# A change to a kernel

A Trainium2 kernel in raw Bass. Each change is traced through the code before it is run; then its result is given, and at the end why.

## The inputs

From the reference program:

~~~python
kernel_name = 'mk_adaln_d2_jaxref_r4_5eec66'
~~~

The reference program's inputs, by name, type and shape:

~~~text
L0_attn_x: float32 [16, 512, 256]
L0_attn_W_ret: float32 [256, 256]
L0_attn_b_ret: float32 [256]
L0_attn_ln1_scale: float32 [256]
L0_attn_ln1_bias: float32 [256]
L0_attn_W1: float32 [256, 1024]
L0_attn_b1: float32 [1024]
L0_attn_W2: float32 [1024, 256]
L0_attn_b2: float32 [256]
L0_attn_ln2_scale: float32 [256]
L0_attn_ln2_bias: float32 [256]
L0_ffn_W_r: float32 [256, 256]
L0_ffn_W_k: float32 [256, 256]
L0_ffn_W_v: float32 [256, 256]
L0_ffn_mu_r: float32 [256]
L0_ffn_mu_k: float32 [256]
L0_c: float32 [16, 256]
L0_wmod: float32 [256, 1536]
L1_attn_w_qkv: float32 [256, 768]
L1_attn_w_out: float32 [256, 256]
L1_ffn_Wq: float32 [256, 256]
L1_ffn_bq: float32 [256]
L1_ffn_Wk: float32 [256, 256]
L1_ffn_bk: float32 [256]
L1_ffn_Wv: float32 [256, 256]
L1_ffn_bv: float32 [256]
L1_ffn_Wo: float32 [256, 256]
L1_ffn_bo: float32 [256]
L1_ffn_router_w: float32 [256, 1]
L1_ffn_router_b: float32 [1]
L1_ffn_W1: float32 [4, 256, 1024]
L1_ffn_b1: float32 [4, 1024]
L1_ffn_W2: float32 [4, 1024, 256]
L1_ffn_b2: float32 [4, 256]
L1_ffn_ln1_g: float32 [256]
L1_ffn_ln1_b: float32 [256]
L1_ffn_ln2_g: float32 [256]
L1_ffn_ln2_b: float32 [256]
L1_c: float32 [16, 256]
L1_wmod: float32 [256, 1536]
~~~

## The kernel

This version passes the check below. Parts that the changes do not touch are left out, as marked.

~~~python
import concourse.bass as bass
from concourse import mybir
from concourse.alu_op_type import AluOpType as ALU
from contextlib import ExitStack
F32 = mybir.dt.float32
BF16 = mybir.dt.bfloat16
ACT = mybir.ActivationFunctionType
AX = mybir.AxisListType
P = 128
C = 256
CB = C // P
T = 512
J = T // P
FF = 1024
FB = FF // P
# ... lines 16 to 20 left out
RING = 4
# ... lines 22 to 31 left out
MROWS = ((0, GA), (0, GB), (1, GA), (1, GB), (1, CBM), (1, SB))
# ... lines 33 to 39 left out
def setup_phase(nc, k, d):
    with ExitStack() as ctx:
        sb = lambda n, s, t=F32: ctx.enter_context(nc.sbuf_tensor("set_" + n, s, t))
        sem = lambda n: nc.alloc_semaphore("set_" + n)
        B = k.B
# ... lines 45 to 55 left out
        cols_done, step, rows_done, stored = sem("cols_done"), sem("step"), sem("rows_done"), sem("stored")
        block = ctx.enter_context(nc.Block())
        @block.sync
        def _(sp):
# ... lines 60 to 67 left out
            sp.dma_start(k.mrows_dram.rearrange("r b c -> b r c"), rowmod[:]).then_inc(stored, 16)
# ... lines 69 to 90 left out
        def _(dve):
# ... lines 92 to 104 left out
            def follow(instruction):
                steps[0] += 1
                instruction.then_inc(step, 1)
                dve.wait_ge(step, steps[0])
# ... lines 109 to 118 left out
class Norm:
# ... lines 120 to 129 left out
    def moments(self, nc, dve, tile, b):
# ... lines 131 to 138 left out
    def rsqrt(self, nc, k, pool, b):
        pool.wait_ge(self.mv_ready, b + 1)
        nc.gpsimd.tensor_tensor(self.ve[:], self.mv[:, :, 1], k.eps[:], ALU.add).then_inc(self.ve_ready, 1)
        pool.wait_ge(self.ve_ready, b + 1)
        nc.gpsimd.tensor_tensor(self.rstd[:], self.ve[:], k.minus_half[:], ALU.pow).then_inc(self.rstd_ready, 1)
    def apply(self, nc, dve, out, tile, b):
        dve.wait_ge(self.rstd_ready, b + 1)
        for j in range(J):
            last = nc.vector.tensor_scalar(out[:, j, :], tile(j), self.mv[:, j, 0:1], self.rstd[:, j:j + 1],
                                           ALU.subtract, ALU.mult)
        return last
def to_channels(nc, k, out, z):
    for cb in range(CB):
# ... lines 152 to 154 left out
def retention_phase(nc, k, d):
    with ExitStack() as ctx:
        sb = lambda n, s, t=F32: ctx.enter_context(nc.sbuf_tensor("ret_" + n, s, t))
        sem = lambda n: nc.alloc_semaphore("ret_" + n)
        B = k.B
# ... lines 160 to 164 left out
        gate = sb("gate", [P, C])
# ... lines 166 to 169 left out
        hT = sb("hT", [P, CB, T])
# ... lines 171 to 177 left out
        ln0, ln1, ln2 = (Norm(nc, ctx, "ret_" + n) for n in ("ln0", "ln1", "ln2"))
        ps = lambda n, s: ctx.enter_context(nc.psum_tensor("ret_" + n, s, F32))
        psA = ps("psA", [P, 2, T])
# ... lines 181 to 183 left out
        weights, rows, x_loaded, gate_loaded = sem("weights"), sem("rows"), sem("x_loaded"), sem("gate_loaded")
        init, hbias_done = sem("init"), sem("hbias_done")
        z0_done, zT_done, hT_done, pre_done = sem("z0_done"), sem("zT_done"), sem("hT_done"), sem("pre_done")
        tanh_done, s_done, scan_done, tT_done = sem("tanh_done"), sem("s_done"), sem("scan_done"), sem("tT_done")
        tok_done, z1_done, z1T_done, h1T_done = sem("tok_done"), sem("z1_done"), sem("z1T_done"), sem("h1T_done")
        h1g_done, h1b_done, ffn1_done, gelu_done = sem("h1g_done"), sem("h1b_done"), sem("ffn1_done"), sem("gelu_done")
        y_done, t2_done, z2_done, gate_done = sem("y_done"), sem("t2_done"), sem("z2_done"), sem("gate_done")
        zg_done, out_done, x_done = sem("zg_done"), sem("out_done"), sem("x_done")
# ... lines 192 to 207 stand in the diff
                dve.wait_ge(x_loaded, 16 * b + 16)
                tile = lambda j: k.x[:, b * J + j, :]
                ln0.moments(nc, dve, tile, b)
                dve.wait_ge(zT_done, b)
                ln0.apply(nc, dve, z0, tile, b).then_inc(z0_done, 1)
            def retention(b):
# ... lines 214 to 219 left out
                nc.vector.scalar_tensor_tensor(tT[:], tT[:], 0.5, hT[:], ALU.mult, ALU.add).then_inc(tT_done, 1)
            def norm1(b):
                dve.wait_ge(tok_done, b + 1)
                tile = lambda j: psA[:, j // 2, (j % 2) * C:(j % 2 + 1) * C]
                ln1.moments(nc, dve, tile, b)
                dve.wait_ge(z1T_done, b)
                dve.wait_ge(h1b_done, b)
                ln1.apply(nc, dve, z1, tile, b).then_inc(z1_done, 1)
            def norm2(b):
# ... lines 229 to 234 left out
                ln2.moments(nc, dve, tile, b)
                ln2.apply(nc, dve, t2, tile, b).then_inc(z2_done, 1)
            def residual(b):
                dve.wait_ge(out_done, b + 1)
                xb = k.x[:, bass.ds(b * J, J), :]
                nc.vector.tensor_tensor(xb, xb, t2[:], ALU.add).then_inc(x_done, 1)
            dve.wait_ge(rows, 16 * len(rowb))
# ... lines 242 to 257 stand in the diff
        def _(pool):
            def add_bias(b):
                pool.wait_ge(z1_done, b + 1)
                pool.wait_ge(t2_done, b)
                nc.gpsimd.tensor_tensor(h1b[:], z1[:], over_tiles(rowb["ln1_scale"][:]), ALU.mult).then_inc(h1g_done, 1)
                pool.wait_ge(h1g_done, b + 1)
                nc.gpsimd.tensor_tensor(h1b[:], h1b[:], over_tiles(hbias[:]), ALU.add).then_inc(h1b_done, 1)
            def gates(b):
                pool.wait_ge(gate_loaded, 16 * b + 16)
                pool.wait_ge(out_done, b)
                nc.gpsimd.tensor_tensor(gate_scale[:], gate[:], rowb["ln2_scale"][:], ALU.mult)
                nc.gpsimd.tensor_tensor(gate_bias[:], gate[:], rowb["ln2_bias"][:], ALU.mult).then_inc(gate_done, 1)
            def scale_out(b):
                pool.wait_ge(z2_done, b + 1)
                pool.wait_ge(gate_done, b + 1)
                nc.gpsimd.tensor_tensor(t2[:], t2[:], over_tiles(gate_scale[:]), ALU.mult).then_inc(zg_done, 1)
# ... lines 274 to 290 stand in the diff
        @block.tensor
        def _(pe):
            def transpose_h(b):
                pe.wait_ge(z0_done, b + 1)
                pe.wait_ge(z1_done, b)
                to_channels(nc, k, psA, z0).then_inc(zT_done, 1)
            def retention_product(b):
                pe.wait_ge(hT_done, b + 1)
                pe.wait_ge(h1T_done, b)
                for db in range(CB):
                    for cb in range(CB):
                        last = nc.tensor.matmul(psB[:, db, :], w_ret[:, cb, db * P:(db + 1) * P], hT[:, cb, :],
                                                start=(cb == 0), stop=(cb == CB - 1))
                last.then_inc(pre_done, 1)
            def transpose_back(b):
                pe.wait_ge(tT_done, b + 1)
                for j in range(J):
                    for cb in range(CB):
                        last = nc.tensor.transpose(psA[:, j // 2, (j % 2) * C + cb * P:(j % 2) * C + (cb + 1) * P],
                                                   tT[:, cb, j * P:(j + 1) * P], k.ident[:])
                last.then_inc(tok_done, 1)
            def transpose_h1(b):
                pe.wait_ge(z1_done, b + 1)
                pe.wait_ge(tanh_done, b + 1)
                to_channels(nc, k, psB, z1).then_inc(z1T_done, 1)
            def hidden(b, blocks):
                for f in blocks:
# ... lines 318 to 324 left out
            def output(b, tiles):
                for j in tiles:
# ... lines 327 to 333 left out
            pe.wait_ge(weights, 48)
            transpose_h(0)
# ... lines 336 to 353 stand in the diff
        def _(act):
            def modulate(b):
                act.wait_ge(zT_done, b + 1)
                act.wait_ge(tT_done, b)
                for cb in range(CB):
                    last = nc.scalar.activation(hT[:, cb, :], psA[:, cb, :], ACT.Identity,
                                                scale=k.mod[:, 0, CA * CB + cb, bass.ds(b, 1)],
                                                bias=k.mod[:, 0, SA * CB + cb, bass.ds(b, 1)])
                last.then_inc(hT_done, 1)
            def sigmoid(b):
# ... lines 364 to 369 left out
                nc.scalar.activation(sT[:], sT[:], ACT.Copy, scale=0.5, bias=0.5).then_inc(s_done, 1)
            def scale_h1(b):
                act.wait_ge(z1T_done, b + 1)
                act.wait_ge(ffn1_done, FB * b)
                for cb in range(CB):
                    last = nc.scalar.activation(h1T[:, cb, :], psB[:, cb, :], ACT.Identity,
                                                scale=col(k, "ln1_scale", cb), bias=col(k, "ln1_bias", cb))
                last.then_inc(h1T_done, 1)
            def gelu(b, blocks):
                for f in blocks:
                    if f == 0:
                        act.wait_ge(y_done, J * b)
                    act.wait_ge(ffn1_done, FB * b + f + 1)
                    nc.scalar.activation(gT[:, f, :], psF[:, f % 2, :], ACT.Gelu_apprx_tanh,
                                         bias=col(k, "b1", f)).then_inc(gelu_done, 1)
            act.wait_ge(init, 1)
# ... lines 386 to 399 stand in the diff
        sb = lambda n, s, t=F32: ctx.enter_context(nc.sbuf_tensor("mix_" + n, s, t))
        sem = lambda n: nc.alloc_semaphore("mix_" + n)
        ps = lambda n, s: ctx.enter_context(nc.psum_tensor("mix_" + n, s, F32))
        B = k.B
        wr, wk, wv = sb("wr", [P, CB, C]), sb("wk", [P, CB, C]), sb("wv", [P, CB, C])
        gate = sb("gate", [P, C])
        z = sb("z", [P, J, C])
        hT = sb("hT", [P, CB, 1 + T])
# ... lines 408 to 412 left out
        ln = Norm(nc, ctx, "mix_ln")
        psA, psK = ps("psA", [P, CB, T]), ps("psK", [P, CB, T])
        psR, psV = ps("psR", [P, J, C]), ps("psV", [P, J, C])
        weights, gate_loaded, zero_done = sem("weights"), sem("gate_loaded"), sem("zero_done")
        z_done, zT_done, hT_done, d_done = sem("z_done"), sem("zT_done"), sem("hT_done"), sem("d_done")
        xk_done, xr_done, k_done, relu_done = sem("xk_done"), sem("xr_done"), sem("k_done"), sem("relu_done")
        sq_done, r_done, sig_done, rg_done = sem("sq_done"), sem("r_done"), sem("sig_done"), sem("rg_done")
        v_done, o_done, x_done = sem("v_done"), sem("o_done"), sem("x_done")
        block = ctx.enter_context(nc.Block())
        @block.sync
# ... lines 423 to 429 stand in the diff
        def _(dve):
            def norm(b):
                tile = lambda j: k.x[:, b * J + j, :]
                ln.moments(nc, dve, tile, b)
                dve.wait_ge(zT_done, b)
                ln.apply(nc, dve, z, tile, b).then_inc(z_done, 1)
            def mix(b):
                dve.wait_ge(hT_done, b + 1)
                now, before = hT[:, :, 1:1 + T], hT[:, :, 0:T]
# ... lines 439 to 441 left out
                for cb in range(CB):
                    last = nc.vector.scalar_tensor_tensor(xkT[:, cb, :], dT[:, cb, :], col(k, "mu_k", cb),
                                                          hT[:, cb, 0:T], ALU.mult, ALU.add)
                last.then_inc(xk_done, 1)
                dve.wait_ge(r_done, b)
                for cb in range(CB):
                    last = nc.vector.scalar_tensor_tensor(xrT[:, cb, :], dT[:, cb, :], col(k, "mu_r", cb),
                                                          hT[:, cb, 0:T], ALU.mult, ALU.add)
                last.then_inc(xr_done, 1)
            def output(b):
                dve.wait_ge(v_done, b + 1)
                dve.wait_ge(rg_done, b + 1)
                dve.wait_ge(x_done, b)
                nc.vector.tensor_tensor(o[:], psV[:], r[:], ALU.mult).then_inc(o_done, 1)
                dve.wait_ge(o_done, b + 1)
                xb = k.x[:, bass.ds(b * J, J), :]
                nc.vector.tensor_tensor(xb, xb, o[:], ALU.add).then_inc(x_done, 1)
            nc.vector.memset(hT[:, :, 0:1], 0.0).then_inc(zero_done, 1)
# ... lines 460 to 470 stand in the diff
            def gate_r(b):
# ... lines 472 to 482 stand in the diff
            def transpose_h(b):
                pe.wait_ge(z_done, b + 1)
                pe.wait_ge(hT_done, b)
                to_channels(nc, k, psA, z).then_inc(zT_done, 1)
            def key(b):
# ... lines 488 to 500 left out
            def receptance(b):
                pe.wait_ge(xr_done, b + 1)
                pe.wait_ge(sig_done, b)
                by_tokens(psR, xrT, wr).then_inc(r_done, 1)
            def value(b):
                pe.wait_ge(sq_done, b + 1)
                pe.wait_ge(o_done, b)
# ... lines 508 to 519 stand in the diff
        @block.scalar
        def _(act):
            def modulate(b):
                act.wait_ge(zT_done, b + 1)
                act.wait_ge(xr_done, b)
                for cb in range(CB):
                    last = nc.scalar.activation(hT[:, cb, 1:1 + T], psA[:, cb, :], ACT.Identity,
                                                scale=k.mod[:, 0, CBM * CB + cb, bass.ds(b, 1)],
                                                bias=k.mod[:, 0, SB * CB + cb, bass.ds(b, 1)])
                last.then_inc(hT_done, 1)
            def activate(b):
                act.wait_ge(k_done, b + 1)
                act.wait_ge(v_done, b)
# ... lines 533 to 535 left out
                act.wait_ge(r_done, b + 1)
                act.wait_ge(o_done, b)
# ... lines 538 to 547 stand in the diff
        sb = lambda n, s, t=F32: ctx.enter_context(nc.sbuf_tensor("rot_" + n, s, t))
        sem = lambda n: nc.alloc_semaphore("rot_" + n)
        ps = lambda n, s: ctx.enter_context(nc.psum_tensor("rot_" + n, s, F32))
        B = k.B
# ... lines 552 to 563 stand in the diff
        psV = ps("psV", [P, 2, T])[:, :, 0:C]
        psT = ps("psT", [P, 2, T])
        weights, z_done, zT_done, hT_done = sem("weights"), sem("z_done"), sem("zT_done"), sem("hT_done")
# ... lines 567 to 600 stand in the diff
                    heads = psQK[:, i, :].rearrange("p (h e) -> p h e", e=HD)
                    nc.vector.tensor_tensor(by_cos[:, i, :].rearrange("p (h e) -> p h e", e=HD), heads,
                                            cos[:, j, :].unsqueeze(1).to_broadcast([P, 2 * NH, HD]), ALU.mult)
                    out = by_sin[:, i, :].rearrange("p (h e) -> p h e", e=HD)
                    H2 = HD // 2
                    for half in range(2):
                        own, other = slice(half * H2, half * H2 + H2), slice(H2 - half * H2, HD - half * H2)
                        last = nc.vector.tensor_tensor(out[:, :, own], heads[:, :, other],
# ... lines 609 to 713 stand in the diff
        sem = lambda n: nc.alloc_semaphore(f"{tag}_{n}")
        ps = lambda n, s: ctx.enter_context(nc.psum_tensor(f"{tag}_{n}", s, F32))
        B = k.B
# ... lines 717 to 735 left out
        psT = ps("psT", [P, 2, 2, T])
# ... lines 737 to 753 left out
        def _(sp):
            def load_group(b, p, g):
                for dst, qk, which in ((qs[p], 0, Q_PARTS), (ks[p], 1, K_PARTS)):
                    for n, part in enumerate(which):
                        src = k.parts_dram[b, part, qk * CB:(qk + 1) * CB].rearrange("n p t -> (n p) t")
# ... lines 759 to 761 left out
            def load_v(b, p):
                sp.dma_start(vd[p][:], k.v_dram[b]).then_inc(v_loaded[p], 16)
# ... lines 764 to 771 left out
            def step(b, p, last_two=False, last=False):
# ... lines 773 to 796 left out
        def _(pe):
# ... lines 798 to 843 left out
            def step(b, i, p, last=False):
# ... lines 845 to 881 left out
        def _(act):
# ... lines 883 to 890 left out
            def read_outputs(b, g):
                act.wait_ge(pv_done, U * b + J * (g + 1))
                act.wait_ge(oT_done, GR * b + g)
                nc.scalar.activation(o_sb[:], psO[:], ACT.Copy).then_inc(evac_done, 1)
            def negate_maxima(b, i, p):
# ... lines 896 to 898 left out
                nc.scalar.activation(mrow[:, 0, :], psM[0:NH, :], ACT.Copy, scale=-1.0).then_inc(mhi_done, 1)
            def step(b, i, p, last=False):
# ... lines 901 to 917 left out
        def _(dve):
# ... lines 919 to 930 left out
            def normalize(b, g):
# ... lines 932 to 940 left out
            def step(b, last=False):
# ... lines 942 to 962 left out
        def _(pool):
# ... lines 964 to 968 left out
            def step(b, i, p, last=False):
                if not last:
                    pool.wait_ge(pv_done, U * b)
                    expand_v(b + 1, i + p, 1 - p)
# ... lines 973 to 984 left out
def output_and_qkv_phase(nc, k, d):
    with ExitStack() as ctx:
        sb = lambda n, s, t=F32: ctx.enter_context(nc.sbuf_tensor("mid_" + n, s, t))
        sem = lambda n: nc.alloc_semaphore("mid_" + n)
        ps = lambda n, s: ctx.enter_context(nc.psum_tensor("mid_" + n, s, F32))
        B = k.B
        NB = 2 * CB
        wo, wq, wk, wv = sb("wo", [P, CB, C]), sb("wq", [P, CB, C]), sb("wk", [P, CB, C]), sb("wv", [P, CB, C])
        bv = sb("bv", [P, C])
        gate = sb("gate", [P, C])
# ... lines 995 to 998 left out
        hT = sb("hT", [P, CB, T])
        rest = sb("rest", [P, 2, T])
        parts = sb("parts", [P, 3, NB, T], BF16)
        v = sb("v", [P, J, C])
        ln = Norm(nc, ctx, "mid_ln")
        psA, psY, psV = ps("psA", [P, CB, T]), ps("psY", [P, J, C]), ps("psV", [P, J, C])
        psQ = ps("psQ", [P, 2, T])
        weights, gate_loaded, att_loaded = sem("weights"), sem("gate_loaded"), sem("att_loaded")
        aT_ps, aT_done, y_done, yg_done, x_done = sem("aT_ps"), sem("aT_done"), sem("y_done"), sem("yg_done"), sem("x_done")
        z_done, zT_done, hT_done, q_done = sem("z_done"), sem("zT_done"), sem("hT_done"), sem("q_done")
        hi_done, rest_done, mid_done, lo_done = sem("hi_done"), sem("rest_done"), sem("mid_done"), sem("lo_done")
        v_done, vb_done, v_stored, parts_stored = sem("v_done"), sem("vb_done"), sem("v_stored"), sem("parts_stored")
# ... lines 1011 to 1013 left out
        def _(sp):
            for ap, src in ((wo, "w_out"), (wq, "Wq"), (wk, "Wk"), (wv, "Wv")):
                sp.dma_start(ap[:], d[src].rearrange("(k p) n -> p k n", p=P)).then_inc(weights, 16)
            sp.dma_start(bv[:], d["rows"][ROWS.index("bv")].partition_broadcast(P)).then_inc(weights, 16)
            def load(b):
                sp.wait_ge(yg_done, b)
                sp.dma_start(gate[:], k.mrows_dram[2, b].partition_broadcast(P)).then_inc(gate_loaded, 16)
                sp.dma_start(att[:], k.att_dram[b]).then_inc(att_loaded, 16)
            def store(b):
                sp.wait_ge(v_stored, 16 * b)
                sp.wait_ge(vb_done, b + 1)
                sp.dma_start(k.v_dram[b], v[:]).then_inc(v_stored, 16)
                sp.wait_ge(parts_stored, 16 * b)
                sp.wait_ge(mid_done, NB * b + NB)
                sp.wait_ge(lo_done, NB * b + NB)
                sp.dma_start(k.parts_dram[b].rearrange("s n p t -> p s n t"), parts[:]).then_inc(parts_stored, 16)
# ... lines 1030 to 1034 left out
            sp.wait_ge(v_stored, 16 * B)
            sp.wait_ge(parts_stored, 16 * B)
# ... lines 1037 to 1049 left out
            def transpose_h(b):
                pe.wait_ge(z_done, b + 1)
                to_channels(nc, k, psA, z).then_inc(zT_done, 1)
# ... lines 1053 to 1079 left out
        def _(act):
# ... lines 1081 to 1084 left out
            def modulate(b):
# ... lines 1086 to 1093 left out
            def split(b):
# ... lines 1095 to 1109 left out
        def _(dve):
            def residual(b):
# ... lines 1112 to 1124 left out
            def add_bias(b):
                dve.wait_ge(v_done, b + 1)
                dve.wait_ge(v_stored, 16 * b)
                nc.vector.tensor_tensor(v[:], psV[:], over_tiles(bv[:]), ALU.add).then_inc(vb_done, 1)
            def split(b, blocks):
                for n in blocks:
                    dve.wait_ge(hi_done, NB * b + n + 1)
                    dve.wait_ge(lo_done, NB * b + max(n - 1, 0))
                    nc.vector.scalar_tensor_tensor(rest[:, n % 2, :], psQ[:, n % 2, :], bias(n), parts[:, 0, n, :],
                                                   ALU.add, ALU.subtract).then_inc(rest_done, 1)
# ... lines 1135 to 1144 left out
        def _(pool):
            def low_parts(b, blocks):
                for n in blocks:
                    pool.wait_ge(mid_done, NB * b + n + 1)
                    if n == 0:
                        pool.wait_ge(parts_stored, 16 * b)
                    nc.gpsimd.tensor_tensor(parts[:, 2, n, :], rest[:, n % 2, :], parts[:, 1, n, :],
                                            ALU.subtract).then_inc(lo_done, 1)
# ... lines 1153 to 1160 left out
def route_phase(nc, k, d):
    with ExitStack() as ctx:
        sb = lambda n, s, t=F32: ctx.enter_context(nc.sbuf_tensor("rou_" + n, s, t))
        sem = lambda n: nc.alloc_semaphore("rou_" + n)
        ps = lambda n, s: ctx.enter_context(nc.psum_tensor("rou_" + n, s, F32))
        B = k.B
        wo = sb("wo", [P, CB, C])
        rowb = {n: sb(f"rowb_{n}", [P, C]) for n in ("bo", "l1_ln1_g", "l1_ln1_b", "router_w")}
        before, ones = sb("before", [P, P]), sb("ones", [P, P])
# ... lines 1170 to 1177 left out
        key, key_f, above = sb("key", [P, J]), sb("key_f", [P, J]), sb("above", [P, J])
# ... lines 1179 to 1185 left out
        ln0, ln1 = Norm(nc, ctx, "rou_ln0"), Norm(nc, ctx, "rou_ln1")
        psA, psY = ps("psA", [P, CB, T]), ps("psY", [P, J, C])
# ... lines 1188 to 1193 left out
        z_done, shift_done, zs_done, src_done = sem("z_done"), sem("shift_done"), sem("zs_done"), sem("src_done")
# ... lines 1195 to 1200 left out
        rounds = B // 2
# ... lines 1202 to 1214 left out
            def step(b, p):
                sp.wait_ge(aT_ps, b + 2)
                load_attention(b + 2)
                sp.wait_ge(copied, b + 1)
                sp.wait_ge(src_done, b + 1)
                load_rows(b + 2, p)
# ... lines 1221 to 1254 left out
            def round_(i, last=False):
                for p in range(2):
                    count(2 * i + p)
                    if not last:
                        project_out(2 * i + p + 2)
# ... lines 1260 to 1278 left out
            def round_(i, last=False):
                for p in range(2):
                    if not (last and p == 1):
                        fill_rows(2 * i + p + 1, i + p, 1 - p)
                    if not last:
                        copy_attention(2 * i + p + 2)
# ... lines 1285 to 1434 left out
def expert_phase(nc, k, d, out):
    with ExitStack() as ctx:
        sb = lambda n, s, t=F32: ctx.enter_context(nc.sbuf_tensor("exp_" + n, s, t))
        sem = lambda n: nc.alloc_semaphore("exp_" + n)
        ps = lambda n, s: ctx.enter_context(nc.psum_tensor("exp_" + n, s, F32))
# ... lines 1440 to 1467 left out
        psX, psH, psT = ps("psX", [P, CB, P]), ps("psH", [P, 2, T]), ps("psT", [P, FB, P])
        psY = ps("psY", [P, C])
        loaded, init, step, plan_done, padded = sem("loaded"), sem("init"), sem("step"), sem("plan_done"), sem("padded")
# ... lines 1471 to 1473 left out
        hT_ps, hT_done, y_done, t_done = sem("hT_ps"), sem("hT_done"), sem("y_done"), sem("t_done")
        tb_done, stats_done, mv_done, ve_done = sem("tb_done"), sem("stats_done"), sem("mv_done"), sem("ve_done")
        rstd_done, zg_done, z_done, u_done = sem("rstd_done"), sem("zg_done"), sem("z_done"), sem("u_done")
        block = ctx.enter_context(nc.Block())
        rounds = NT // RING
# ... lines 1479 to 1555 left out
            def normalize(c, p):
                dve.wait_ge(rstd_done, c + 1)
                nc.vector.scalar_tensor_tensor(t[p][:], t[p][:], mv[:, p % 2, 0:1], rowb["l1_ln2_g"][:],
                                               ALU.subtract, ALU.mult).then_inc(zg_done, 1)
                dve.wait_ge(zg_done, c + 1)
                nc.vector.scalar_tensor_tensor(t[p][:], t[p][:], rstd[:, p % 2:p % 2 + 1], rowb["l1_ln2_b"][:],
                                               ALU.mult, ALU.add).then_inc(z_done, 1)
# ... lines 1563 to 1640 left out
            def round_(i, last=False):
                for p in range(RING):
                    c = RING * i + p
                    if not (last and p >= RING - 2):
                        copy_x(c + 2, p % 2)
                    if not (last and p == RING - 1):
                        relu(c + 1)
# ... lines 1648 to 1656 left out
            def rsqrt(c, p):
                pool.wait_ge(mv_done, c + 1)
                nc.gpsimd.tensor_tensor(ve[:], mv[:, p % 2, 1:2], k.eps[:, 0:1], ALU.add).then_inc(ve_done, 1)
                pool.wait_ge(ve_done, c + 1)
                nc.gpsimd.tensor_tensor(rstd[:, p % 2:p % 2 + 1], ve[:], k.minus_half[:, 0:1], ALU.pow
                                        ).then_inc(rstd_done, 1)
# ... lines 1663 to 1672 left out
            def round_(i, last=False):
                for p in range(RING):
                    finish(RING * i + p, p)
                    if not (last and p == RING - 1):
                        rsqrt(RING * i + p + 1, p + 1)
# ... lines 1678 to 1692 left out
def build(nc, d, out, B, upto="all"):
    k = Core()
    k.B = B
    with ExitStack() as ctx:
        sb = lambda n, s, t=F32: ctx.enter_context(nc.sbuf_tensor(n, s, t))
# ... lines 1698 to 1706 left out
        k.mrows_dram = nc.dram_tensor("mrows", (len(MROWS), B, C), F32, kind="Internal").ap()
# ... lines 1708 to 1716 left out
        k.parts_dram = nc.dram_tensor("parts_dram", (B, 3, 2 * CB, P, T), BF16, kind="Internal").ap()
        k.att_dram = nc.dram_tensor("att_dram", (B, P, J, C), F32, kind="Internal").ap()
        k.v_dram = nc.dram_tensor("v_dram", (B, P, J, C), F32, kind="Internal").ap()
# ... lines 1720 to 1763 left out
    B = f("L0_c").shape[0]
# ... lines 1765 to 1804 left out
    B = arrays["cT0"].shape[1]
# ... lines 1806 to 1812 left out
~~~

## The check

Each version is built for the chip and then run in the instruction-level simulator with its race detector on. The run must end, and the outputs must be finite and agree with the reference within bounds. A version can fail by a data race, a semaphore race, a deadlock, NaN or inf, wrong values, a read of memory that it has not written, or a refusal by the build. The simulator fills memory that was never written with NaN and refuses most reads of bytes that still belong to an earlier tile.

## Change 1, to the kernel above

~~~diff
--- before.py
+++ after.py
@@ -192,16 +192,27 @@
         block = ctx.enter_context(nc.Block())
         @block.sync
         def _(sp):
+            for b in range(2):
+                sp.wait_ge(x_loaded, 16 * b)
+                sp.dma_start(k.x[:, b * J:(b + 1) * J, :],
+                             d["x"][b * J:(b + 1) * J].rearrange("j p c -> p j c")).then_inc(x_loaded, 16)
             for ap, src in ((w_ret, "W_ret"), (w1, "W1"), (w2, "W2")):
                 sp.dma_start(ap[:], d[src].rearrange("(k p) n -> p k n", p=P)).then_inc(weights, 16)
             for n, ap in rowb.items():
                 sp.dma_start(ap[:], d["rows"][ROWS.index(n)].partition_broadcast(P)).then_inc(rows, 16)
-            with sp.Fori(0, B) as b:
-                sp.wait_ge(x_loaded, 16 * b)
+            def load_x(b):
                 sp.dma_start(k.x[:, bass.ds(b * J, J), :],
                              d["x"][bass.ds(b * J, J)].rearrange("j p c -> p j c")).then_inc(x_loaded, 16)
+            def load_gate(b):
+                sp.dma_start(gate[:], k.mrows_dram[0, b].partition_broadcast(P)).then_inc(gate_loaded, 16)
+            load_gate(0)
+            with sp.Fori(1, B - 1) as b:
+                sp.wait_ge(x_loaded, 16 * b)
+                load_x(b + 1)
                 sp.wait_ge(gate_done, b)
-                sp.dma_start(gate[:], k.mrows_dram[0, b].partition_broadcast(P)).then_inc(gate_loaded, 16)
+                load_gate(b)
+            sp.wait_ge(gate_done, B - 1)
+            load_gate(B - 1)
         @block.vector
         def _(dve):
             def norm0(b):
@@ -242,16 +253,21 @@
             nc.vector.tensor_scalar(half_b_ret[:], k.cols[:, COLS["b_ret"][0]:COLS["b_ret"][0] + CB], 0.5, None,
                                     ALU.mult)
             nc.vector.tensor_tensor(hbias[:], rowb["ln1_bias"][:], rowb["b2"][:], ALU.add).then_inc(init, 1)
+            def step(b, last=False):
+                retention(b + 1)
+                norm1(b + 1)
+                if not last:
+                    norm0(b + 2)
+                norm2(b)
+                residual(b)
             norm0(0)
             retention(0)
             norm1(0)
-            if True:
-                with dve.Fori(0, B - 1) as b:
-                    norm0(b + 1)
-                    retention(b + 1)
-                    norm1(b + 1)
-                    norm2(b)
-                    residual(b)
+            norm0(1)
+            step(0)
+            with dve.Fori(1, B - 2) as b:
+                step(b)
+            step(B - 2, last=True)
             norm2(B - 1)
             residual(B - 1)
         @block.gpsimd
@@ -274,17 +290,22 @@
                 pool.wait_ge(zg_done, b + 1)
                 nc.gpsimd.tensor_tensor(t2[:], t2[:], over_tiles(gate_bias[:]), ALU.add).then_inc(out_done, 1)
             pool.wait_ge(init, 1)
+            def step(b, last=False):
+                gates(b)
+                ln1.rsqrt(nc, k, pool, b + 1)
+                if not last:
+                    ln0.rsqrt(nc, k, pool, b + 2)
+                ln2.rsqrt(nc, k, pool, b)
+                scale_out(b)
+                add_bias(b + 1)
             ln0.rsqrt(nc, k, pool, 0)
             ln1.rsqrt(nc, k, pool, 0)
+            ln0.rsqrt(nc, k, pool, 1)
             add_bias(0)
-            if True:
-                with pool.Fori(0, B - 1) as b:
-                    gates(b)
-                    ln0.rsqrt(nc, k, pool, b + 1)
-                    ln1.rsqrt(nc, k, pool, b + 1)
-                    ln2.rsqrt(nc, k, pool, b)
-                    scale_out(b)
-                    add_bias(b + 1)
+            step(0)
+            with pool.Fori(1, B - 2) as b:
+                step(b)
+            step(B - 2, last=True)
             gates(B - 1)
             ln2.rsqrt(nc, k, pool, B - 1)
             scale_out(B - 1)
@@ -336,18 +357,19 @@
             retention_product(0)
             transpose_back(0)
             transpose_h1(0)
-            if True:
-                with pe.Fori(0, B - 1) as b:
-                    hidden(b, range(0, 5))
-                    transpose_h(b + 1)
-                    hidden(b, range(5, 6))
-                    retention_product(b + 1)
-                    hidden(b, range(6, 8))
-                    output(b, range(0, 1))
-                    transpose_back(b + 1)
-                    output(b, range(1, 3))
-                    transpose_h1(b + 1)
-                    output(b, range(3, 4))
+            def step(b):
+                hidden(b, range(0, 2))
+                transpose_h(b + 1)
+                hidden(b, range(2, 4))
+                retention_product(b + 1)
+                hidden(b, range(4, 8))
+                transpose_back(b + 1)
+                output(b, range(0, 2))
+                transpose_h1(b + 1)
+                output(b, range(2, 4))
+            step(0)
+            with pe.Fori(1, B - 1) as b:
+                step(b)
             hidden(B - 1, range(FB))
             output(B - 1, range(J))
         @block.scalar
@@ -386,14 +408,16 @@
             modulate(0)
             sigmoid(0)
             scale_h1(0)
-            if True:
-                with act.Fori(0, B - 1) as b:
-                    gelu(b, range(0, 5))
-                    modulate(b + 1)
-                    gelu(b, range(5, 6))
-                    sigmoid(b + 1)
-                    gelu(b, range(6, 8))
-                    scale_h1(b + 1)
+            def step(b):
+                gelu(b, range(0, 2))
+                modulate(b + 1)
+                gelu(b, range(2, 4))
+                sigmoid(b + 1)
+                gelu(b, range(4, 8))
+                scale_h1(b + 1)
+            step(0)
+            with act.Fori(1, B - 1) as b:
+                step(b)
             gelu(B - 1, range(FB))
 def channel_mix_phase(nc, k, d):
     with ExitStack() as ctx:
@@ -423,7 +447,8 @@
         def _(sp):
             for ap, src in ((wr, "W_rT"), (wk, "W_kT"), (wv, "W_vT")):
                 sp.dma_start(ap[:], d[src].rearrange("(k p) n -> p k n", p=P)).then_inc(weights, 16)
-            with sp.Fori(0, B) as b:
+            sp.dma_start(gate[:], k.mrows_dram[1, 0].partition_broadcast(P)).then_inc(gate_loaded, 16)
+            with sp.Fori(1, B) as b:
                 sp.wait_ge(rg_done, b)
                 sp.dma_start(gate[:], k.mrows_dram[1, b].partition_broadcast(P)).then_inc(gate_loaded, 16)
         @block.vector
@@ -460,11 +485,16 @@
             dve.wait_ge(zero_done, 1)
             norm(0)
             mix(0)
-            if True:
-                with dve.Fori(0, B - 1) as b:
-                    norm(b + 1)
-                    mix(b + 1)
-                    output(b)
+            norm(1)
+            mix(1)
+            norm(2)
+            output(0)
+            with dve.Fori(1, B - 2) as b:
+                mix(b + 1)
+                norm(b + 2)
+                output(b)
+            mix(B - 1)
+            output(B - 2)
             output(B - 1)
         @block.gpsimd
         def _(pool):
@@ -472,11 +502,13 @@
                 pool.wait_ge(sig_done, b + 1)
                 pool.wait_ge(gate_loaded, 16 * b + 16)
                 nc.gpsimd.tensor_tensor(r[:], r[:], over_tiles(gate[:]), ALU.mult).then_inc(rg_done, 1)
-            ln.rsqrt(nc, k, pool, 0)
-            if True:
-                with pool.Fori(0, B - 1) as b:
-                    ln.rsqrt(nc, k, pool, b + 1)
-                    gate_r(b)
+            for b in range(3):
+                ln.rsqrt(nc, k, pool, b)
+            gate_r(0)
+            with pool.Fori(1, B - 2) as b:
+                ln.rsqrt(nc, k, pool, b + 2)
+                gate_r(b)
+            gate_r(B - 2)
             gate_r(B - 1)
         @block.tensor
         def _(pe):
@@ -508,12 +540,14 @@
                 by_tokens(psV, kT, wv).then_inc(v_done, 1)
             pe.wait_ge(weights, 48)
             transpose_h(0)
-            if True:
-                with pe.Fori(0, B - 1) as b:
-                    key(b)
-                    transpose_h(b + 1)
-                    receptance(b)
-                    value(b)
+            def step(b):
+                key(b)
+                transpose_h(b + 1)
+                receptance(b)
+                value(b)
+            step(0)
+            with pe.Fori(1, B - 1) as b:
+                step(b)
             key(B - 1)
             receptance(B - 1)
             value(B - 1)
@@ -538,10 +572,11 @@
                 nc.scalar.activation(r[:], psR[:], ACT.Sigmoid).then_inc(sig_done, 1)
             act.wait_ge(zero_done, 1)
             modulate(0)
-            if True:
-                with act.Fori(0, B - 1) as b:
-                    modulate(b + 1)
-                    activate(b)
+            modulate(1)
+            activate(0)
+            with act.Fori(1, B - 1) as b:
+                modulate(b + 1)
+                activate(b)
             activate(B - 1)
 def rotary_qkv_phase(nc, k, d):
     with ExitStack() as ctx:
@@ -552,12 +587,12 @@
         w = sb("w_qkv", [P, CB, 3 * C])
         cos, sin = sb("cos", [P, J, HD]), sb("sin", [P, J, HD])
         z = sb("z", [P, J, C])
-        hT = sb("hT", [P, CB, T])
+        hT = [sb(f"hT{i}", [P, CB, T]) for i in range(2)]
         by_cos, by_sin = sb("by_cos", [P, 2, 2 * C]), sb("by_sin", [P, 2, 2 * C])
-        rot = sb("rot", [P, J, 2 * C])
+        rot = [sb(f"rot{i}", [P, J, 2 * C]) for i in range(2)]
         rest = sb("rest", [P, 2, T])
-        parts = sb("parts", [P, 3, 2 * CB, T], BF16)
-        v = sb("v", [P, J, C])
+        parts = [sb(f"parts{i}", [P, 3, 2 * CB, T], BF16) for i in range(2)]
+        v = [sb(f"v{i}", [P, J, C]) for i in range(2)]
         ln = Norm(nc, ctx, "rot_ln")
         psA = ps("psA", [P, CB, T])
         psQK = ps("psQK", [P, 2, 2 * C])
@@ -567,34 +602,40 @@
         qk_done, v_done, prod_done, rot_done = sem("qk_done"), sem("v_done"), sem("prod_done"), sem("rot_done")
         vcopy_done, rT_done, hi_done = sem("vcopy_done"), sem("rT_done"), sem("hi_done")
         rest_done, mid_done, lo_done = sem("rest_done"), sem("mid_done"), sem("lo_done")
-        parts_stored, v_stored = sem("parts_stored"), sem("v_stored")
+        parts_stored = [sem(f"parts_stored{i}") for i in range(2)]
+        v_stored = [sem(f"v_stored{i}") for i in range(2)]
         block = ctx.enter_context(nc.Block())
         NB = 2 * CB
+        assert NB == J
+        rounds = B // 2
         @block.sync
         def _(sp):
             sp.dma_start(w[:], d["w_qkv"].rearrange("(k p) n -> p k n", p=P)).then_inc(weights, 16)
             sp.dma_start(cos[:], d["cos"]).then_inc(weights, 16)
             sp.dma_start(sin[:], d["sin"]).then_inc(weights, 16)
-            with sp.Fori(0, B) as b:
-                sp.wait_ge(v_stored, 16 * b)
-                sp.wait_ge(vcopy_done, J * b + J)
-                sp.dma_start(k.v_dram[b], v[:]).then_inc(v_stored, 16)
-                sp.wait_ge(parts_stored, 16 * b)
-                sp.wait_ge(hi_done, NB * b + NB)
-                sp.wait_ge(mid_done, NB * b + NB)
-                sp.wait_ge(lo_done, NB * b + NB)
-                sp.dma_start(k.parts_dram[b].rearrange("s n p t -> p s n t"), parts[:]).then_inc(parts_stored, 16)
-            sp.wait_ge(v_stored, 16 * B)
-            sp.wait_ge(parts_stored, 16 * B)
+            with sp.Fori(0, rounds) as i:
+                for p in range(2):
+                    b = 2 * i + p
+                    sp.wait_ge(vcopy_done, J * b + J)
+                    sp.dma_start(k.v_dram[b], v[p][:]).then_inc(v_stored[p], 16)
+                    sp.wait_ge(hi_done, NB * b + NB)
+                    sp.wait_ge(mid_done, NB * b + NB)
+                    sp.wait_ge(lo_done, NB * b + NB)
+                    sp.dma_start(k.parts_dram[b].rearrange("s n p t -> p s n t"), parts[p][:]
+                                 ).then_inc(parts_stored[p], 16)
+            for p in range(2):
+                sp.wait_ge(v_stored[p], 16 * rounds)
+                sp.wait_ge(parts_stored[p], 16 * rounds)
         @block.vector
         def _(dve):
-            def norm(b):
-                tile = lambda j: k.x[:, b * J + j, :]
-                ln.moments(nc, dve, tile, b)
-                dve.wait_ge(zT_done, b)
-                ln.apply(nc, dve, z, tile, b).then_inc(z_done, 1)
-            def rotate(b):
-                for j in range(J):
+            def moments(b):
+                ln.moments(nc, dve, lambda j: k.x[:, b * J + j, :], b)
+            def normalize(b):
+                if not (isinstance(b, int) and b == 0):
+                    dve.wait_ge(zT_done, b)
+                ln.apply(nc, dve, z, lambda j: k.x[:, b * J + j, :], b).then_inc(z_done, 1)
+            def rotate(b, tiles):
+                for j in tiles:
                     i = j % 2
                     dve.wait_ge(qk_done, J * b + j + 1)
                     dve.wait_ge(rot_done, J * b + max(j - 1, 0))
@@ -609,105 +650,149 @@
                                                        sin[:, j, own].unsqueeze(1).to_broadcast([P, 2 * NH, H2]),
                                                        ALU.mult)
                     last.then_inc(prod_done, 1)
-            def split(b):
-                for n in range(NB):
+            def split(b, p, blocks):
+                for n in blocks:
                     dve.wait_ge(hi_done, NB * b + n + 1)
                     dve.wait_ge(lo_done, NB * b + max(n - 1, 0))
-                    nc.vector.tensor_tensor(rest[:, n % 2, :], psT[:, n % 2, :], parts[:, 0, n, :],
+                    nc.vector.tensor_tensor(rest[:, n % 2, :], psT[:, n % 2, :], parts[p][:, 0, n, :],
                                             ALU.subtract).then_inc(rest_done, 1)
-            norm(0)
-            with dve.Fori(0, B - 1) as b:
-                rotate(b)
-                norm(b + 1)
-                split(b)
-            rotate(B - 1)
-            split(B - 1)
+            def round_(i, last=False):
+                for p in range(2):
+                    b = 2 * i + p
+                    for j in range(J):
+                        if not (last and p == 1):
+                            rotate(b + 1, [j])
+                        split(b, p, [j])
+                        if j == 0 and not last:
+                            moments(b + 2)
+                        if j == 1 and not last:
+                            normalize(b + 2)
+            for b in range(2):
+                moments(b)
+                normalize(b)
+            rotate(0, range(J))
+            round_(0)
+            with dve.Fori(1, rounds - 1) as i:
+                round_(i)
+            round_(rounds - 1, last=True)
         @block.gpsimd
         def _(pool):
-            def add_rotated(b):
-                for j in range(J):
+            def add_rotated(b, p, tiles):
+                for j in tiles:
                     pool.wait_ge(prod_done, J * b + j + 1)
-                    if j == 0:
-                        pool.wait_ge(rT_done, NB * b)
-                    nc.gpsimd.tensor_tensor(rot[:, j, :], by_cos[:, j % 2, :], by_sin[:, j % 2, :],
+                    if j == 0 and not (isinstance(b, int) and b < 2):
+                        pool.wait_ge(rT_done, NB * (b - 1))
+                    nc.gpsimd.tensor_tensor(rot[p][:, j, :], by_cos[:, j % 2, :], by_sin[:, j % 2, :],
                                             ALU.add).then_inc(rot_done, 1)
-            def low_parts(b):
-                for n in range(NB):
+            def low_parts(b, p, blocks):
+                for n in blocks:
                     pool.wait_ge(mid_done, NB * b + n + 1)
-                    nc.gpsimd.tensor_tensor(parts[:, 2, n, :], rest[:, n % 2, :], parts[:, 1, n, :],
+                    nc.gpsimd.tensor_tensor(parts[p][:, 2, n, :], rest[:, n % 2, :], parts[p][:, 1, n, :],
                                             ALU.subtract).then_inc(lo_done, 1)
-            ln.rsqrt(nc, k, pool, 0)
-            with pool.Fori(0, B - 1) as b:
-                add_rotated(b)
-                ln.rsqrt(nc, k, pool, b + 1)
-                low_parts(b)
-            add_rotated(B - 1)
-            low_parts(B - 1)
+            def round_(i, last=False):
+                for p in range(2):
+                    b = 2 * i + p
+                    for j in range(J):
+                        if not (last and p == 1):
+                            add_rotated(b + 1, 1 - p, [j])
+                        if j == 1 and not last:
+                            ln.rsqrt(nc, k, pool, b + 2)
+                        low_parts(b, p, [j])
+            for b in range(2):
+                ln.rsqrt(nc, k, pool, b)
+            add_rotated(0, 0, range(J))
+            round_(0)
+            with pool.Fori(1, rounds - 1) as i:
+                round_(i)
+            round_(rounds - 1, last=True)
         @block.tensor
         def _(pe):
             def transpose_h(b):
                 pe.wait_ge(z_done, b + 1)
                 pe.wait_ge(hT_done, b)
                 to_channels(nc, k, psA, z).then_inc(zT_done, 1)
-            def project(b):
-                pe.wait_ge(hT_done, b + 1)
-                for j in range(J):
+            def project(b, p, tiles):
+                for j in tiles:
+                    if j == 0:
+                        pe.wait_ge(hT_done, b + 1)
                     tok = slice(j * P, (j + 1) * P)
                     pe.wait_ge(prod_done, J * b + max(j - 1, 0))
                     for cb in range(CB):
-                        last = nc.tensor.matmul(psQK[:, j % 2, :], hT[:, cb, tok], w[:, cb, 0:2 * C],
+                        last = nc.tensor.matmul(psQK[:, j % 2, :], hT[p][:, cb, tok], w[:, cb, 0:2 * C],
                                                 start=(cb == 0), stop=(cb == CB - 1))
                     last.then_inc(qk_done, 1)
                     pe.wait_ge(vcopy_done, J * b + max(j - 1, 0))
                     for cb in range(CB):
-                        last = nc.tensor.matmul(psV[:, j % 2, :], hT[:, cb, tok], w[:, cb, 2 * C:3 * C],
+                        last = nc.tensor.matmul(psV[:, j % 2, :], hT[p][:, cb, tok], w[:, cb, 2 * C:3 * C],
                                                 start=(cb == 0), stop=(cb == CB - 1))
                     last.then_inc(v_done, 1)
-            def transpose_rotated(b):
-                pe.wait_ge(rot_done, J * b + J)
-                for n in range(NB):
+            def transpose_rotated(b, p, blocks):
+                for n in blocks:
+                    if n == 0:
+                        pe.wait_ge(rot_done, J * b + J)
                     pe.wait_ge(rest_done, NB * b + max(n - 1, 0))
                     for j in range(J):
-                        last = nc.tensor.transpose(psT[:, n % 2, j * P:(j + 1) * P], rot[:, j, n * P:(n + 1) * P],
+                        last = nc.tensor.transpose(psT[:, n % 2, j * P:(j + 1) * P], rot[p][:, j, n * P:(n + 1) * P],
                                                    k.ident[:])
                     last.then_inc(rT_done, 1)
+            def round_(i, last=False):
+                for p in range(2):
+                    b = 2 * i + p
+                    for j in range(J):
+                        if not (last and p == 1):
+                            project(b + 1, 1 - p, [j])
+                        transpose_rotated(b, p, [j])
+                        if j == 2 and not last:
+                            transpose_h(b + 2)
             pe.wait_ge(weights, 48)
             transpose_h(0)
-            project(0)
-            with pe.Fori(0, B - 1) as b:
-                transpose_h(b + 1)
-                transpose_rotated(b)
-                project(b + 1)
-            transpose_rotated(B - 1)
+            transpose_h(1)
+            project(0, 0, range(J))
+            round_(0)
+            with pe.Fori(1, rounds - 1) as i:
+                round_(i)
+            round_(rounds - 1, last=True)
         @block.scalar
         def _(act):
-            def modulate(b):
+            def modulate(b, p):
                 act.wait_ge(zT_done, b + 1)
-                act.wait_ge(v_done, J * b)
+                if not (isinstance(b, int) and b < 2):
+                    act.wait_ge(v_done, J * (b - 1))
                 for cb in range(CB):
-                    last = nc.scalar.activation(hT[:, cb, :], psA[:, cb, :], ACT.Identity,
+                    last = nc.scalar.activation(hT[p][:, cb, :], psA[:, cb, :], ACT.Identity,
                                                 scale=k.mod[:, 1, CA * CB + cb, bass.ds(b, 1)],
                                                 bias=k.mod[:, 1, SA * CB + cb, bass.ds(b, 1)])
                 last.then_inc(hT_done, 1)
-            def copy_v(b):
-                act.wait_ge(v_stored, 16 * b)
-                for j in range(J):
+            def copy_v(b, i, p, tiles):
+                for j in tiles:
+                    if j == 0 and not (isinstance(i, int) and i == 0):
+                        act.wait_ge(v_stored[p], 16 * i)
                     act.wait_ge(v_done, J * b + j + 1)
-                    nc.scalar.activation(v[:, j, :], psV[:, j % 2, :], ACT.Copy).then_inc(vcopy_done, 1)
-            def split(b):
-                act.wait_ge(parts_stored, 16 * b)
-                for n in range(NB):
+                    nc.scalar.activation(v[p][:, j, :], psV[:, j % 2, :], ACT.Copy).then_inc(vcopy_done, 1)
+            def split(b, i, p, blocks):
+                for n in blocks:
+                    if n == 0 and not (isinstance(i, int) and i == 0):
+                        act.wait_ge(parts_stored[p], 16 * i)
                     act.wait_ge(rT_done, NB * b + n + 1)
-                    nc.scalar.activation(parts[:, 0, n, :], psT[:, n % 2, :], ACT.Copy).then_inc(hi_done, 1)
+                    nc.scalar.activation(parts[p][:, 0, n, :], psT[:, n % 2, :], ACT.Copy).then_inc(hi_done, 1)
                     act.wait_ge(rest_done, NB * b + n + 1)
-                    nc.scalar.activation(parts[:, 1, n, :], rest[:, n % 2, :], ACT.Copy).then_inc(mid_done, 1)
-            modulate(0)
-            copy_v(0)
-            with act.Fori(0, B - 1) as b:
-                modulate(b + 1)
-                split(b)
-                copy_v(b + 1)
-            split(B - 1)
+                    nc.scalar.activation(parts[p][:, 1, n, :], rest[:, n % 2, :], ACT.Copy).then_inc(mid_done, 1)
+            def round_(i, last=False):
+                for p in range(2):
+                    b = 2 * i + p
+                    for j in range(J):
+                        if not (last and p == 1):
+                            copy_v(b + 1, i + p, 1 - p, [j])
+                        split(b, i, p, [j])
+                        if j == 2 and not last:
+                            modulate(b + 2, p)
+            modulate(0, 0)
+            modulate(1, 1)
+            copy_v(0, 0, 0, range(J))
+            round_(0)
+            with act.Fori(1, rounds - 1) as i:
+                round_(i)
+            round_(rounds - 1, last=True)
 def attention_phase(nc, k, tag, causal):
     with ExitStack() as ctx:
         sb = lambda n, s, t=F32: ctx.enter_context(nc.sbuf_tensor(f"{tag}_{n}", s, t))
~~~

### Trace

1. Hunks in order.
 - Retention sync: two Python-unrolled loads of `k.x`, then `load_x(b + 1)` in `Fori(1, B - 1)`; `x_loaded`, `gate_loaded`, `gate_done`.
 - Retention vector and pool: `norm0` and `ln0.rsqrt` run two batches ahead.
 - Retention tensor and scalar: hidden/gelu blocks regrouped, touching psA, psB, psF.
 - Channel mix: the first trip is peeled, `norm(b + 2)` runs early, and rsqrt 0, 1 and 2 come ahead of `gate_r(0)`.
 - Rotary: `hT`, `rot`, `parts` and `v` become pairs, and the stored semaphores are split by parity. Work is interleaved per tile in `round_`.

2. Retention x loads, old form. `sp.wait_ge(x_loaded, 16 * b)` stands before load b. Load b goes out only after loads 0..b-1 have brought 16b, so one x load is in flight at a time.

3. Retention x loads, new form, first trips. Load 0 goes out at value 0. Load 1 follows `wait_ge(x_loaded, 16)`, hence after load 0 has landed. The weight and row DMAs and `load_gate(0)` follow, none of which waits. Then b=1: `sp.wait_ge(x_loaded, 16 * b)` asks for 16, which load 0 alone supplied and which was already met before load 1. `load_x(2)` is issued next. Does any line between make load 1 land? The `gate_done` wait comes after `load_x`, and the weight DMAs do not wait for it. So loads 1 and 2 may be in flight together, both adding to `x_loaded`.

4. The consumer. `dve.wait_ge(x_loaded, 16 * b + 16)` in `norm0(1)` asks for 32. By `x_loaded` alone, the value is 16 after load 0, and the other 16 can come partly from load 2 while load 1 still has bytes outstanding. The Trainium skill's page on DMA bandwidth and descriptors says that a DMA's increments come from up to 16 engines finishing independently, that two DMAs in flight on one semaphore can let such a wait pass early, and that completion is not FIFO per issuing engine. Being on the same sync queue therefore does not by itself order the two loads' increments.

5. Middle trip, b=5. Before it the queue waited `gate_done` for 4, so `gates(3)` is finished. Pool's preceding `step(2)` held `ln0.rsqrt(4)`, whose `moments(4)` needed `x_loaded` 80. The new wait also asks for 80. Load 5 ends at 96 and may be open when load 6 is issued. `norm0(5)` waits for 96, which load 5 and load 6 can both feed. The overlap recurs on every trip. On the last trip, b=B-2, loads B-2 and B-1 share it too.

6. Gate loads in the same queue. `load_gate(0)`, then `gate_done` ≥ b before `load_gate(b)`. `gates(b-1)` waited for `gate_loaded` 16b before its increment, so only one gate load is open. The final `gate_done` B-1 precedes load B-1. These are ordered.

7. Retention compute, suspecting a cycle. Vector runs retention(1), norm1(1), norm0(2), norm2(0); pool runs ln1.rsqrt(1), ln0.rsqrt(2), ln2.rsqrt(0). The orders match. Does `norm0(2)` overwrite z0 too early? `zT_done` 2 is required, given by `transpose_h(1)`. `transpose_h(2)` writes psA only after `z1_done` 2, when norm1(1) has read psA. Scalar runs gelu 0-1, modulate, gelu 2-3, sigmoid, gelu 4-7, scale_h1, parallel to the tensor order. The bodies of `hidden` and `output` are left out, so their waits cannot be checked. No cycle appears in the printed lines.

8. Channel mix. Vector: mix(1) waits `hT_done` 2 and `r_done` 1. Tensor gives key(0), transpose_h(1), receptance(0); transpose_h(1) needs `z_done` 2 from norm(1), already ahead. modulate(1) waits `xr_done` 1, from mix(0). norm(2) waits `zT_done` 2, met before mix(1). Pool's three early rsqrts need moments 0, 1 and 2, all ahead of output(0), which is what needs gate_r(0). Last: norm(B-1) at b=B-3, then mix(B-1). Indices end correctly. The gate load for b waits `rg_done` b, after the previous gate read.

9. Rotary buffers. modulate(b) into `hT[p]` waits `v_done` 4(b-1): for b=2 that is 4, batch 0 fully projected, and QK matmuls precede V on the in-order tensor queue. `rot[p]` for b=2 waits `rT_done` 4, all transposes of batch 0. `parts[p]` and `v[p]` in round i wait their own semaphore at 16i, so the store from round i-1 has landed. Were the removed sync waits on the stores needed? For round i, store b waits `vcopy_done` 4b+4, which follows scalar's wait on `v_stored[p]` 16i; `parts_stored[p]` is chained likewise through `hi_done`. Each stored semaphore has one DMA open, in contrast with `x_loaded`.

10. Rotary order and last round. Tensor's transpose_h(b+2) follows transpose block 2 and needs normalize, which vector places after split 1; pool gives rsqrt at j == 1 before low part 1; vector's moments come at j == 0. modulate(b+2) after split 2 is consistent. The last round with p=1 drops the missing batch on all engines. New operands keep their previous engines and memory kinds. Growth is 4+8+12+4 = 28 KiB per partition; the total cannot be formed because the size of `k.x` is left out.

11. Weighing. Everything traced after the retention loads closes in the printed lines. The x-load hunk leaves two DMAs adding to `x_loaded` while vector waits for a value either can complete. That exists on every schedule as an unordered increment, although the early pass depends on timing. Reading `k.x` before load b has landed is its consequence. The expected first report is the wait met by different increments, in the retention phase.

Verdict before the run: it fails with a semaphore race (chance of passing: 12 in 100).

### Result

The version failed with a semaphore race.

~~~text
SemaphoreRace: DVE (I-383) waits for semaphore $115 ret_x_loaded >= 48, which can be met by SP (I-284) (incremented it to 48) and also by SP (I-284) (incremented it to 64): on hardware the wait may pass after either.
~~~

## Trying a fix

Trace step 3 found this fault. In the message, SP (I-284) is the looped `load_x(b + 1)`: load 2 raises `ret_x_loaded` to 48 and load 3 to 64. Trip b=2 waits only for 32, so both can feed the DVE wait for 48.

~~~diff
--- before.py
+++ after.py
@@ -208,5 +208,5 @@
             load_gate(0)
             with sp.Fori(1, B - 1) as b:
-                sp.wait_ge(x_loaded, 16 * b)
+                sp.wait_ge(x_loaded, 16 * b + 16)
                 load_x(b + 1)
                 sp.wait_ge(gate_done, b)
~~~

Before load b+1, loads 0 to b must now have brought 16b+16, so one x load is open at a time. Each later increment follows those that `norm0` counted. The wait needs only loads already issued, so it adds no cycle, and the early prefetch stays. The remaining risk is a second fault hidden by the first: the left-out retention bodies, or the rotary prologue, where `moments(1)` directly follows `normalize(0)` on shared Norm buffers. Chance of passing: 77 in 100.

The patched version passed the check.

The pass confirms that the new wait closes the reported race and that the check finds no second fault; it does not test the other hunks one by one, and the patched version was not run on a chip. The patch cures the fault. It gives up the overlap of two x loads, while each is still issued a batch ahead. The left-out retention bodies and the rotary prologue raised no report. The printed lines show no other place to mend.

## Why change 1 failed

What decides is the rule that a wait that has to show a DMA's landing is sound only if increments it does not count are ordered after it or after those it counts. The old loop issued each load after all earlier ones had landed, which gave that order. The new loop issued load b+1 after a wait that only loads 0 to b-1 had to meet, so load b could still be open. The Trainium skill's page on DMA bandwidth and descriptors reports stale partitions seen on trn2 when two DMAs in flight shared a semaphore, so a chip could read old bytes of `k.x`; this kernel was not run there.

The trace in hindsight. The forecast of a semaphore race in the retention phase was right. Steps 3 and 5 decided it, and they hold.

Step 4 worked on the wait for 32 and loads 1 and 2; the message names the next case of the recurrence in step 5. It says nothing about the earlier pair; the repaired wait at b=1 orders that one too.

Step 7 rested on left-out bodies of `hidden` and `output`. The patched version keeps the reordered phases, so that doubt is settled for the check.

To carry over. When a DMA load is moved one batch ahead on a shared semaphore, recompute the issuing queue's wait. Where nothing else has shown the consumer that the load before it has landed, the new load's increments must come after the consumer's wait for that load, or after the increments which that wait counts; otherwise two open loads can meet that wait together. Raising the queue's wait to cover the load just before the new one is one way to get this order, and a semaphore for each load in flight is another.
